# A change to a kernel

A Trainium2 kernel in raw Bass. Each change is traced through the code before it is run; then its result is given, and at the end why.

## The inputs

From the reference program:

~~~python
kernel_name = 'mk_xattn_ffn_d2_seqx_r8_ec6e37'
~~~

The reference program's inputs, by name, type and shape:

~~~text
x: float32 [4, 512, 128]
ctx_1024: float32 [4, 154, 128]
mask_BxS2_if0: int32 [4, 154]
L0_xattn_Wk: float32 [128, 128]
L0_xattn_bk: float32 [128]
L0_xattn_Wv: float32 [128, 128]
L0_xattn_bv: float32 [128]
L0_xattn_Wq: float32 [128, 128]
L0_xattn_bq: float32 [128]
L0_xattn_Woff: float32 [80, 128]
L0_xattn_boff: float32 [80]
L0_xattn_Wo: float32 [128, 128]
L0_xattn_bo: float32 [128]
L0_ffn_gate_w: float32 [32, 128]
L0_ffn_w1: float32 [32, 128, 96]
L0_ffn_w3: float32 [32, 128, 96]
L0_ffn_w2: float32 [32, 96, 128]
L0_ffn_e_bias: float32 [32]
L1_xattn_Wq: float32 [16, 128, 8]
L1_xattn_bq: float32 [16, 8]
L1_xattn_Wk: float32 [16, 128, 8]
L1_xattn_bk: float32 [16, 8]
L1_xattn_Wv: float32 [16, 128, 8]
L1_xattn_bv: float32 [16, 8]
L1_xattn_gamma: float32 [128]
L1_xattn_beta: float32 [128]
L1_ffn_gate_W: float32 [8, 128]
L1_ffn_W_gate: float32 [8, 512, 128]
L1_ffn_W_up: float32 [8, 512, 128]
L1_ffn_W_down: float32 [8, 128, 512]
~~~

## The kernel

This version passes the check below. Parts that the changes do not touch are left out, as marked.

~~~python
import math
from collections import namedtuple
from contextlib import ExitStack
import concourse.bass as bass
from concourse import mybir
F32 = mybir.dt.float32
F32R = mybir.dt.float32r
BF16 = mybir.dt.bfloat16
I32 = mybir.dt.int32
U32 = mybir.dt.uint32
ALU = mybir.AluOpType
ACT = mybir.ActivationFunctionType
AX_X = mybir.AxisListType.X
P = 128
B, S, D = 4, 512, 128
M = 154
H, HD = 16, 8
NK = 5
QT = S // P
GH = 4
NG = H // GH
HK = H * NK
CW = 162
E0, I0, K0 = 32, 96, 4
# ... lines 25 to 29 left out
NT = B * QT
TOKENS = B * S
STEPS = NG * NK
ALL_STEPS = B * STEPS
PREP_SLOTS = 17
OH_LEAD = 2
# ... lines 36 to 41 stand in the diff
PT_BANK = (7, 1)
SHIFT_USES = (("xn0", 0), ("xn0", 1), ("xn0", 2), ("xn1", 0), ("xn0", 3), ("xn1", 1), ("xn1", 2))
# ... lines 44 to 50 left out
POST_USES = ("ctxT", "y", "xnT", "lg", "rank")
T0 = K0 * TOKENS // P + E0
REGION = TOKENS + P
XS_ROWS = E0 * REGION + T0 * P
PAIRS = T0 // 2
# ... lines 56 to 61 stand in the diff
SCALED = [it for it in range(1, SINK - 1) if it + 1 not in SHIFTED]
K1 = 2
# ... lines 64 to 66 left out
GATHERED = [16 * K0 * B] * QT + [0] * 2
SCATTERED = [16 * K0 * NT // 2] * 2 + [0]
# ... lines 69 to 85 left out
SIDE = {}
# ... lines 87 to 107 left out
class Steps:
    def __init__(self, eng, sem):
        self.eng, self.sem, self.n = eng, sem, 0
    def tick(self, ins):
        self.n += 1
        return ins.then_inc(self.sem, 1)
# ... lines 114 to 116 left out
    def link(self, ins):
        self.tick(ins)
        self.settle()
def seq_kernel(nc, a, out):
    ctx = ExitStack()
    with ctx:
        def sb(name, shape, dt=F32, where=ctx):
            return where.enter_context(nc.sbuf_tensor(name, shape, dt))
        def sem(name):
            return ctx.enter_context(nc.semaphore(name))
        PS = ctx.enter_context(nc.psum_tensor("PS", [P, 8, 512], F32))
        index = nc.dram_tensor("index", [2, HK, S], BF16).ap()
        xs = nc.dram_tensor("xs", [XS_ROWS, D], F32).ap()
# ... lines 130 to 133 left out
        pcol = sb("pcol", [P, 8 + GH])
# ... lines 135 to 149 left out
        bcol = sb("bcol", [P, 2])
        wq1 = sb("wq1", [D, NG * P])
# ... lines 152 to 157 stand in the diff
        gw0 = sb("gw0", [D, E0])
        eb0 = sb("eb0", [P, E0])
        gw1 = sb("gw1", [D, E1])
        irow = sb("irow", [P, P])
# ... lines 162 to 166 left out
        cx = sb("cx", [D, B, CW])
        XR = sb("XR", [P, NT, D])
# ... lines 169 to 172 left out
        yrow0 = sb("yrow0", [P, NT, K0], I32)
# ... lines 174 to 176 left out
        efilli = sb("efilli", [1, E0], I32)
        nil = sb("nil", [P, D])
# ... lines 179 to 185 left out
        ssb = lambda name, shape, dt=F32: sb(name, shape, dt, s_ctx)
# ... lines 187 to 209 left out
        ee = ssb("ee", [P, NK, QT * GH])
        coef = ssb("coef", [P, 2, QT * GH, NK, 2])
        sm = ssb("sm", [P, 3, QT * GH])
        ctok = ssb("ctok", [P, QT, D])
        ctxT = ssb("ctxT", [D, S])
        xn1T = ctxT
        rsc = ssb("rsc", [P, QT, E0])
        rbi = ssb("rbi", [P, QT, E0])
        rmx = ssb("rmx", [P, QT, 8])
# ... lines 219 to 228 stand in the diff
        Kbd = ksb("Kbd", [P, B, NG, GH, 160], F32R)
        Kb2 = ksb("Kb2", [P, B, NG, P], F32R)
# ... lines 231 to 234 left out
        p_ctx = ExitStack()
        psb = lambda name, shape, dt=F32: sb(name, shape, dt, p_ctx)
        tn = psb("tn", [P, 4, E0])
        tni = psb("tni", [P, E0], I32)
        tpast = psb("tpast", [P, 2, E0])
        ttab = psb("ttab", [P, 4])
        tabi = psb("tabi", [1, 2, P], I32)
        with ExitStack() as key_ctx:
            ktmp = sb("ktmp", [P, 2 * B, NG // 2, M], F32, key_ctx)
            khi = sb("khi", [P, 2 * B, NG // 2, M], F32R, key_ctx)
        x0 = psb("x0", [P, XB0, D])
        x0h = psb("x0h", [D, 2, 2 * P], F32R)
        x0l = psb("x0l", [D, 2, 2 * P], F32R)
        s0 = psb("s0", [P, 2, 2, I0])
# ... lines 249 to 255 stand in the diff
            w0r = sb("w0r", [D, E0 * 2 * I0], F32, raw_ctx)
        w0l = psb("w0l", [D, E0 * 2 * I0], F32R)
        wd0 = psb("wd0", [I0, E0 * D])
        p_ctx.close()
        a_ctx = kv_ctx
        asb = lambda name, shape, dt=F32: sb(name, shape, dt, a_ctx)
        qf = asb("qf", [P, 2, NG, S], F32R)
# ... lines 263 to 269 stand in the diff
        nmh = asb("nmh", [P, QT, GH], F32R)
        rden = asb("rden", [P, QT, GH])
        att = asb("att", [P, 2, QT, D])
        xn2 = asb("xn2", [P, QT, D])
        pnT = asb("pnT", [D, S])
        xn3T = asb("xn3T", [D, S])
# ... lines 276 to 328 left out
        f_ctx.close()
        names = """consts_in late_in experts0_in consts_made experts0_high experts0_low
# ... lines 331 to 340 stand in the diff
            z_in0 z_in1 z_in2 z_in3
            xg_ps xgh_ready xgl_ready gate_ps upp_ps sg1_ready h1_ready hT1_ps hT1_ready y1_ps yo_ready
# ... lines 343 to 358 left out
        def piece(n, pieces):
            width = E0 * 2 * I0 // pieces
            return slice(n * width, (n + 1) * width)
        def steps():
            for g in range(ALL_STEPS + STEPS + POST_LAST + 1 - STEPS):
                yield g
# ... lines 365 to 371 stand in the diff
            sp.dma_start(XR[:, 0:QT], a["x"][0:1].rearrange("a (t p) d -> p (a t) d", p=P)).then_inc(s["consts_in"], 16)
            consts = [(ident[:], a["ident"]), (wq0[:], a["wq0"]), (bq0[:], a["bq0"]), (bcol[:], a["bcol"]), (cx[:], a["cx"]),
                      (mski[:], a["mask"]),
                      (onerow[:], a["onerow"]), (woff[:], a["woff"]), (pcol[:], a["pcol"]), (jmask[:], a["jmask"]), (locrow[:], a["locrow"]),
                      (wkv[:], a["wkv"]), (bkv[:], a["bkv"]), (vrow[:], a["vrow"]), (vtail[:], a["vtail"])]
            assert len(consts) + 1 == N_CONSTS
            for dst_, src in consts:
                sp.dma_start(dst_, src).then_inc(s["consts_in"], 16)
            late = [(XR[:, QT:], a["x"][1:].rearrange("a (t p) d -> p (a t) d", p=P)), (irow[:], a["irow"]), (upper[:], a["upper"]), (bo[:], a["bo"]), (wo[:], a["wo"]), (gw0[:], a["gw0"]),
# ... lines 381 to 384 left out
            for dst_, src in late:
                sp.dma_start(dst_, src).then_inc(s["late_in"], 16)
            sp.wait_ge(s["consts_made"], 2)
            spare = xs[E0 * REGION:E0 * REGION + E0 * P].rearrange("(c p) d -> p c d", p=P)
            sp.dma_start(spare, nil[:].unsqueeze(1).to_broadcast([P, E0, D])).then_inc(s["fill_out"], 16)
# ... lines 390 to 394 left out
            def spread(g):
# ... lines 396 to 400 left out
                rows = index[b % 2, GH * n:GH * n + GH]
                landed = s["oh_in%d" % (g % SLOTS_OH)]
                sp.dma_start(oh[:, g % SLOTS_OH, 0:GH, :], rows.unsqueeze(0).to_broadcast([P, GH, S])).then_inc(landed, 16)
                sp.dma_start(oh[:, g % SLOTS_OH, GH, :], rows.unsqueeze(0).to_broadcast([P // GH, GH, S])).then_inc(landed, 16)
            store_index(0)
            for g in range(ALL_STEPS):
                b, n = divmod(g, STEPS)
# ... lines 408 to 410 left out
            def load_tile(i):
                if i % 4 == 0:
# ... lines 413 to 419 stand in the diff
            sp.wait_ge(s["fill_out"], 16 * (E0 + 1))
            for j in range(2):
                sp.wait_ge(s["scattered%d" % j], SCATTERED[j])
            sp.wait_ge(s["tables_made"], 2)
            sp.wait_ge(s["kbd_ready"], 2 * B)
# ... lines 425 to 431 left out
            def store_rows(b):
# ... lines 433 to 435 left out
                sp.dma_start(xrows[b * S:(b + 1) * S].rearrange("(t p) d -> p t d", p=P), xn3[:, b % 2]).then_inc(s["xrows_out"], 16)
# ... lines 437 to 442 left out
            sp.wait_ge(s["ot_ps"], B * NG)
            sp.wait_ge(s["ot_ev"], B * NG)
# ... lines 445 to 458 left out
        def _(pool):
            pool.memset(nil[:], 0.0).then_inc(s["consts_made"], 1)
            pool.memset(T2[:], 0.0).then_inc(s["consts_made"], 1)
            pool.memset(rmask[:, QT, :], 0.0).then_inc(s["consts_made"], 1)
            pool.wait_ge(s["consts_in"], 16 * N_CONSTS)
            pool.tensor_copy(jmaskb[:], jmask[:]).then_inc(s["consts_made"], 1)
            c = Steps(pool, s["pool_step"])
            def prep(b, n):
                if n == 0:
                    for i in range(2):
                        if b:
                            pool.wait_ge(s["prep_ps"], prep_use(b - 1, "tab1") + 1)
                        src = cx[:, b, P + i:P + i + 32].unsqueeze(2).to_broadcast([D, 32, GH])
                        pool.tensor_copy(ctail[:, i, :].rearrange("p (r j) -> p r j", j=GH), src).then_inc(s["tails"], 1)
                if n == 3:
                    if b == 0:
                        pool.wait_ge(s["late_in"], 16 * N_LATE)
# ... lines 476 to 481 stand in the diff
                for i, (at, _, ch) in enumerate(table_slots(b, 11, 13)):
                    if n == at:
# ... lines 484 to 487 left out
                        pool.tensor_tensor(tabr, tabf, tt[:, 0, ch], ALU.subtract).then_inc(s["tab_split"], 1)
                        pool.wait_ge(s["tab_split"], 2 * b + i + 1)
                        c.link(pool.tensor_copy(tt[:, 1, ch], tabr))
                        pool.tensor_tensor(tt[:, 2, ch], tabr, tt[:, 1, ch], ALU.subtract).then_inc(s["tab_ready"], 1)
# ... lines 492 to 505 left out
            for g in steps():
# ... lines 507 to 510 left out
                preps, posts = parts(g)
                for b, n in preps:
                    prep(b, n)
                for b, n in posts:
                    if n >= SCATTER_FIRST:
                        scatter_rows(b, n - SCATTER_FIRST)
            for z in (V2d[:], NMp[:]):
                pool.memset(z, 0.0).then_inc(s["zeros_made"], 1)
# ... lines 519 to 525 stand in the diff
                if b:
                    pool.wait_ge(s["x2_ready"], b)
                t = n // 2
                for k in range(n % 2 * 2, n % 2 * 2 + 2):
                    pool.indirect_dma_start(yb[:, b % 2, t, k, :], None, ys[:],
                                            bass.IndirectOffsetOnAxis(ap=yrow0[:, QT * b + t, k:k + 1], axis=0))\
                        .then_inc(s["gathered%d" % t], 16)
            def add_results(b, n):
                y = yb[:, b % 2]
                if n < 2:
                    half = slice(2 * n, 2 * n + 2)
                    for t in (2 * n, 2 * n + 1):
                        pool.wait_ge(s["gathered%d" % t], 16 * K0 * (b + 1))
# ... lines 539 to 541 left out
                else:
                    c.link(pool.tensor_tensor(y[:, :, 0], y[:, :, 0], y[:, :, 1], ALU.add))
                    rows = XR[:, b * QT:(b + 1) * QT]
                    pool.tensor_tensor(rows, rows, y[:, :, 0], ALU.add).then_inc(s["x2_ready"], 1)
            def add_beta(b):
                rows = XR[:, b * QT:(b + 1) * QT]
                pool.wait_ge(s["xn2_ready"], b + 1)
                pool.tensor_tensor(rows, rows, beta[:].unsqueeze(1).to_broadcast([P, QT, D]), ALU.add).then_inc(s["beta_added"], 1)
            def add_attention(b):
                rows = XR[:, b * QT:(b + 1) * QT]
# ... lines 552 to 556 left out
                pool.tensor_tensor(rows, rows, att[:, b % 2], ALU.add).then_inc(s["x3_ready"], 1)
            def split_expert(n):
                high, low, raw = ((wg1h, wg1l, wg1r), (wu1h, wu1l, wu1r))[n // E1]
                cols = slice(n % E1 * F1D, (n % E1 + 1) * F1D)
# ... lines 561 to 602 left out
        def _(act):
            logs = Steps(act, s["act_step"])
            def deviation(nrm, x, n):
                act.wait_ge(s["var" + x], n)
                logs.link(act.activation(nrm.log[:], nrm.var[:], ACT.Ln))
                act.activation(nrm.rstd[:], nrm.log[:], ACT.Exp, scale=-0.5).then_inc(s["rs" + x], 1)
# ... lines 609 to 613 left out
            def prep(b, n):
                rows = XR[:, b * QT:(b + 1) * QT]
                if n == 1:
                    deviation(NA, "0", b + 1)
                if n == 2:
                    norm_apply(NA, rows, xn0, b, "xn0").then_inc(s["xn0_ready"], 1)
# ... lines 620 to 623 left out
                if n == 4:
                    act.wait_ge(s["prep_ps"], prep_turn(b, "qT") + 1)
                    act.activation(qT[:], prep_bank(b, "qT"), ACT.Identity, bias=bcol[:, 0:1]).then_inc(s["prep_read"], 1)
                if n == 6:
# ... lines 628 to 640 stand in the diff
                    act.mul(ctxT[:], PS[:, 0, :], 0.5).then_inc(s["post_read"], 1)
                if n == 13:
                    deviation(NB, "1", b + 1)
                    if b == B - 1:
                        keys(0)
                if n == 14 and b < B - 1:
                    if b >= 2:
                        act.wait_ge(s["scattered%d" % (b % 2)], 16 * QT * K0 * (b // 2))
# ... lines 649 to 652 left out
                if n == 16:
# ... lines 654 to 658 left out
                    act.activation(rsc[:], rsc[:], ACT.Exp, scale=-1.0).then_inc(s["scored"], 1)
# ... lines 660 to 662 left out
            def tail_one_hot(g):
# ... lines 664 to 667 left out
                act.activation(tail, tail, ACT.Relu, bias=pcol[:, 6:7], scale=-1.0).then_inc(s["oh_tail"], 1)
# ... lines 669 to 674 left out
            for g in steps():
# ... lines 676 to 688 left out
                if g > NK and g % NK == 2 and g < ALL_STEPS + NK:
                    q = g // NK - 1
                    act.wait_ge(s["sc_in"], q + 1)
                    act.activation(ee[:], sc[:], ACT.Exp, scale=0.5 * INV_SQRT).then_inc(s["sc_exp"], 1)
                if g + OH_LEAD < ALL_STEPS:
                    tail_one_hot(g + OH_LEAD)
                preps, posts = parts(g)
                for b, n in preps:
                    prep(b, n)
                for b, n in posts:
                    post(b, n)
                if g >= HIGH_FIRST and (g - HIGH_FIRST) % 3 == 0 and (g - HIGH_FIRST) // 3 < HIGH_PIECES:
# ... lines 701 to 714 stand in the diff
                if m >= 2:
                    act.wait_ge(s["gu_ps"], m - 1)
                act.copy(x0h[:, m % 2, :], PS[:, 0, 0:2 * P]).then_inc(s["x0h_ready"], 1)
            def values(b, n):
                kind = KV_KINDS[n]
                bank = PS[:, KV_BANKS[n % 2 if b else 0], :]
# ... lines 721 to 755 left out
                for n in range(len(KV_KINDS)):
                    values(b, n)
# ... lines 758 to 767 stand in the diff
                    if u >= 1:
                        act.wait_ge(s["ot_ps"], u)
                    act.wait_ge(s["s_b"], u + 1)
                    act.activation(Ex[:, 2:4, :], PS[:, 0:2, :], ACT.Exp, scale=INV_SQRT).then_inc(s["e_b"], 1)
                    act.wait_ge(s["s_c"], u + 1)
                    act.activation(Ex2[:], PS[:, 5, :], ACT.Exp, scale=INV_SQRT).then_inc(s["e_c"], 1)
                if part == 1:
                    act.wait_ge(s["s_a"], u + 1)
                    act.activation(Ex[:, 0:2, :], PS[:, 0:2, :], ACT.Exp, scale=INV_SQRT).then_inc(s["e_a"], 1)
                if part == 2:
                    act.wait_ge(s["ot_ps"], u + 1)
                    if u >= 1:
                        act.wait_ge(s["side_ps"], SIDE["ott", (u - 1) // NG, (u - 1) % NG] + 1)
                    act.copy(ots[:], PS[:, 5, :]).then_inc(s["ot_ev"], 1)
            for r in range(FRONT_FIRST, PERIOD * (B - 1) + BACK_LAST + 1):
# ... lines 783 to 786 left out
                for b in range(B):
# ... lines 788 to 790 left out
                    if q == -8:
                        act.wait_ge(s["side_ps"], SIDE["xn2T", b, 0] + 1)
                        act.copy(pnT[:], PS[:, 4, :]).then_inc(s["side_read"], 1)
# ... lines 794 to 799 left out
                    if q == 23:
                        act.wait_ge(s["side_ps"], SIDE["xn3T", b, 0] + 1)
                        act.copy(xn3T[:], PS[:, 4, :]).then_inc(s["side_read"], 1)
# ... lines 803 to 842 left out
        def _(dve):
# ... lines 844 to 862 left out
            c = Steps(dve, s["dve_step"])
            def prep(b, n):
                rows = XR[:, b * QT:(b + 1) * QT]
# ... lines 866 to 895 left out
                if n == 13:
# ... lines 897 to 902 left out
                    dve.tensor_tensor(dxf[:], v0[:], v1[:], ALU.subtract).then_inc(s["index_ready"], 1)
                for i, (at, use, _) in enumerate(table_slots(b, 11, 13)):
                    if n == at:
# ... lines 906 to 913 left out
                        dve.tensor_tensor(t4[:, :, :, 1, :], ps[:, 1], t4[:, :, :, 0, :], ALU.subtract).then_inc(s["tab_f"], 1)
# ... lines 915 to 919 left out
                if n == 15:
                    dve.wait_ge(s["tab_ready"], 2 * b + 1)
                    for p in range(3):
                        last = dve.tensor_tensor(T2[:, b % 2, p].rearrange("p g (h c) -> p g h c", h=GH),
                                                 T1[:, b % 2, p, 1, :].rearrange("p (g h c) -> p g h c", g=NG, h=GH),
                                                 jmaskb[:].unsqueeze(1).unsqueeze(3).to_broadcast([P, NG, GH, 32]), ALU.mult)
                    last.then_inc(s["t2_ready"], 1)
                if n == 16:
                    dve.wait_ge(s["prep_ps"], prep_turn(b, "dxT") + 1)
# ... lines 929 to 934 stand in the diff
                    dve.wait_ge(s["post_ps"], post_use(b, "y") + 1)
                    dve.wait_ge(s["bias_added"], b + 1)
                    dve.tensor_tensor(rows, rows, PS[:, 2, :].rearrange("p (t d) -> p t d", t=QT), ALU.add).then_inc(s["post_read"], 1)
                    dve.wait_ge(s["post_read"], post_use(b, "y") + 1)
# ... lines 939 to 944 stand in the diff
                if n == 14:
                    if b < B - 1:
                        norm_shift(NB, "1", b + 1)
                    else:
                        dve.wait_ge(s["scattered%d" % (b % 2)], 16 * QT * K0 * (b // 2))
                        norm_apply(NB, rows, xn1[:, b % 2], "1", b + 1).then_inc(s["xn1_ready"], 1)
                if n == 17:
                    dve.wait_ge(s["scored"], b + 1)
                    c.link(dve.tensor_tensor(rbi[:], rsc[:], eb0[:].unsqueeze(1).to_broadcast([P, QT, E0]), ALU.add))
# ... lines 954 to 963 left out
                if n == 20:
                    with nc.allow_low_precision("sums of zeros and ones, at most one"):
                        dve.reduce_sum(rmask[:, 0:QT, :], roh[:].rearrange("p t k e -> p t e k"), AX_X).then_inc(s["mask_ready"], 1)
# ... lines 967 to 973 left out
                if n == 23:
# ... lines 975 to 977 left out
                    dve.tensor_tensor(efill[:], efill[:], rank[:, QT, :], ALU.add).then_inc(s["post_read"], 1)
                    if b == B - 1:
                        dve.wait_ge(s["post_read"], post_use(b, "rank") + 1)
                        dve.tensor_copy(efilli[:], efill[0:1]).then_inc(s["tables_made"], 1)
                    c.link(dve.tensor_tensor(rtmp[:], roh[:], rpos[:].unsqueeze(2).to_broadcast([P, QT, K0, E0]), ALU.mult))
                    mine = slice(b * QT, (b + 1) * QT)
# ... lines 984 to 1006 left out
            def combine(q):
                b, g = divmod(q, NG)
                dve.wait_ge(s["vw_ready"], q + 1)
                if g == 0 and b:
                    dve.wait_ge(s["post_ps"], post_use(b - 1, "ctxT") + 1)
                dve.reduce_sum(ctok[:, :, g * GH * HD:(g + 1) * GH * HD],
                               vv[:, q % 3].rearrange("p (t j) c k s -> p t (j c) (k s)", t=QT), AX_X).then_inc(s["comb_done"], 1)
            for n in FIRST_DVE:
                prep(0, n)
            def one_hot(g):
# ... lines 1017 to 1019 left out
                dve.tensor_scalar(main, main, pcol[:, 0:1], None, ALU.is_equal).then_inc(s["oh_main"], 1)
            for g in range(OH_LEAD):
                one_hot(g)
            for g in steps():
# ... lines 1024 to 1043 left out
                    combine(B * NG - 1)
                preps, posts = parts(g)
                for b, n in preps:
# ... lines 1047 to 1062 stand in the diff
            c.link(dve.reduce_sum(ttab[:, 0:1], tpast[:, 1, :], AX_X))
            c.tick(dve.tensor_scalar(ttab[:, 1:2], ttab[:, 3:4], float(E0 - 1), None, ALU.min))
            c.tick(dve.scalar_tensor_tensor(out=ttab[:, 0:1], in0=pcol[:, 0:1], scalar=float(P), in1=ttab[:, 0:1], op0=ALU.mult, op1=ALU.add))
            c.settle()
            dve.sem_inc(s["table_ready"], 1)
            dve.wait_ge(s["columns_turned"], 1)
            dve.tensor_copy(tabi[:], PS[0:1, 1, 0:2 * P].rearrange("p (v i) -> p v i", v=2)).then_inc(s["tables_made"], 1)
            ids = chosen[:].rearrange("p t k -> p (t k)")
# ... lines 1071 to 1087 stand in the diff
                if n // 2 == 0:
                    c.link(dve.tensor_tensor(tsel[:, part], ids[:, part].unsqueeze(2).to_broadcast(shape),
                                             irow[:, 0:E0].unsqueeze(1).to_broadcast(shape), ALU.is_equal))
                if n // 2 == 1:
                    c.link(dve.tensor_tensor(tsel[:, part], tsel[:, part], skip.unsqueeze(1).to_broadcast(shape), ALU.mult))
# ... lines 1093 to 1099 stand in the diff
                    dve.wait_ge(s["gu_ps"], m - 1)
                dve.tensor_tensor(x0l[:, m % 2, :], PS[:, 0, 0:2 * P], x0h[:, m % 2, :].bitcast(F32), ALU.subtract).then_inc(s["x0l_ready"], 1)
# ... lines 1102 to 1120 left out
            for t in range(QT):
                if t == 0:
                    dve.wait_ge(s["zeros_made"], 2)
                dve.wait_ge(s["gathered%d" % t], 16 * K0)
# ... lines 1125 to 1130 left out
            def maxima(b, j):
                for n, (kind, g, t) in enumerate(MAX_UNITS):
# ... lines 1133 to 1136 left out
                    dve.wait_ge(s["mx_ps"], u + 1)
                    if kind == "turn":
                        q = qf[:, b % 2, g, :]
                        dve.tensor_tensor(q, q.bitcast(F32), PS[:, bank, :], ALU.add).then_inc(s["mx_used"], 1)
                        continue
                    src = PS[:, bank:bank + 2, :].rearrange("p a (j m) -> p (a j) m", j=2)[:, :, 0:M]
                    dve.reduce_max(nmx[:, t, :], src, AX_X).then_inc(s["mx_used"], 1)
                    if t == QT - 1:
                        dve.wait_ge(s["mx_used"], u + 1)
# ... lines 1146 to 1148 left out
                        dve.scalar_tensor_tensor(out=nm[:, :, :, 25], in0=nmx[:], scalar=-1.0, in1=nmh[:].bitcast(F32),
                                                 op0=ALU.mult, op1=ALU.subtract).then_inc(s["nm_ready"], 1)
# ... lines 1151 to 1161 stand in the diff
                    dve.wait_ge(s["x3_ready"], b - 1)
                pt = PS[:, 4, :].rearrange("p (t j c) -> p t j c", t=QT, j=GH)
                c.link(dve.reciprocal(rden[:], pt[:, :, :, HD]))
                av = att[:, b % 2, :, g * GH * HD:(g + 1) * GH * HD].rearrange("p t (j c) -> p t j c", j=GH)
                for t in range(QT):
                    last = dve.tensor_tensor(av[:, t], pt[:, t, :, 0:HD], rden[:, t, :].unsqueeze(2).to_broadcast([P, GH, HD]), ALU.mult)
                last.then_inc(s["side_read"], 1)
            for r in range(FRONT_FIRST, PERIOD * (B - 1) + BACK_LAST + 1):
# ... lines 1170 to 1179 left out
                for b in range(B):
                    q = r - PERIOD * b
                    rows = XR[:, b * QT:(b + 1) * QT]
# ... lines 1183 to 1185 left out
                    if q == -9:
                        if b:
                            dve.wait_ge(s["side_read"], SIDE["xn2T", b - 1, 0] + 1)
                        norm_apply(NA, rows, xn2, "2", b + 1).then_inc(s["xn2_ready"], 1)
                    if q == 13:
                        dve.wait_ge(s["side_read"], SIDE["ott", b, NG - 1] + 1)
# ... lines 1192 to 1276 left out
            ntile, start = tcnt[:, 0, :], tcnt[:, 1, :]
# ... lines 1278 to 1342 left out
            for i in range(B):
                dve.wait_ge(s["z_in%d" % i], 16 * K1)
                for k in range(K1):
                    for t in range(QT):
                        row = i * QT + t
# ... lines 1348 to 1353 left out
        def _(pe):
# ... lines 1355 to 1358 left out
            def prep(b, n):
# ... lines 1360 to 1382 left out
                for at, use, ch in table_slots(b, 10, 12):
                    if n == at:
# ... lines 1385 to 1388 left out
                        for i in range(2):
                            rows = ctail[:, i, :] if ch else cx[:, b, i:i + P]
# ... lines 1391 to 1401 left out
                    last.then_inc(s["prep_ps"], 1)
            def keys(i):
# ... lines 1404 to 1414 stand in the diff
                if n == 9:
                    pe.wait_ge(s["comb_done"], NG * (b + 1))
# ... lines 1417 to 1419 left out
                if n == 10:
                    if b == 0:
                        pe.wait_ge(s["late_in"], 16 * N_LATE)
                    pe.wait_ge(s["post_read"], post_use(b, "ctxT") + 1)
# ... lines 1424 to 1441 left out
                if n == 22:
                    pe.wait_ge(s["mask_ready"], b + 1)
                    if b == 0:
                        pe.wait_ge(s["consts_made"], 7)
                    pe.matmul(PS[:, 3, P:P + (QT + 1) * E0], upperb[:], rmask[:].rearrange("p t e -> p (t e)"), start=True, stop=False,
                              skip_group_check=True)
                    for t in range(QT):
                        o = PS[:, 3, P + (t + 1) * E0:P + (QT + 1) * E0].rearrange("p (t e) -> p t e", e=E0)
                        last = pe.matmul(o, onesb[:], rmask[:, t:t + 1, :].to_broadcast([P, QT - t, E0]), start=False,
# ... lines 1451 to 1457 stand in the diff
                slot = g % SLOTS_OH
                o = PS[:, 5 + g % 2, :]
# ... lines 1460 to 1484 left out
            for g in steps():
# ... lines 1486 to 1489 left out
                preps, posts = parts(g)
                for b, n in preps:
                    prep(b, n)
                for b, n in posts:
                    post(b, n)
            pe.wait_ge(s["table_ready"], 1)
# ... lines 1496 to 1502 stand in the diff
            pe.wait_ge(s["experts0_low"], LOW_PIECES)
            def turn_pair(m):
# ... lines 1505 to 1523 left out
            pe.wait_ge(s["k_ev"], 2 * B)
            def experts_of(m):
                _, e = nc.values_load_multi_w_load_instructions(tabi[0:1, 1, 2 * m:2 * m + 4], [mybir.EngineType.PE], min_val=0, max_val=E0 - 1)
# ... lines 1527 to 1573 left out
            def side(*use):
                if SIDE[use]:
                    pe.wait_ge(s["side_read"], SIDE[use])
            def maxima(b, j):
                for n, (kind, g, t) in enumerate(MAX_UNITS):
# ... lines 1579 to 1582 left out
                    if n == 0:
                        pe.wait_ge(s["kbd_ready"], 2 * (b + 1))
                    if u >= 2:
                        pe.wait_ge(s["mx_used"], u - 1)
                    elif u == 0:
                        pe.wait_ge(s["v_ev"], 2 * B)
                    if kind == "turn":
                        pe.wait_ge(s["nm_ready"], NG * b + g + 1)
# ... lines 1591 to 1597 stand in the diff
                                             start=True, stop=True)
                    last.then_inc(s["mx_ps"], 1)
            def turn_output(b, g):
                side("ott", b, g)
                pe.wait_ge(s["ot_ev"], NG * b + g + 1)
# ... lines 1603 to 1605 left out
            def scores(b, g, part):
                u = NG * b + g
                q = qf[:, b % 2, g, :]
                if part == 0:
                    pe.wait_ge(s["mx_used"], N_MAX * b + MAX_UNITS.index(("turn", g, 0)) + 1)
                    if u == 0:
                        pe.wait_ge(s["k_ev"], 2 * B)
                    if u:
                        pe.wait_ge(s["ot_ev"], u)
                    for h in range(2, 4):
                        last = pe.matmul(PS[:, h - 2, :], Kbd[:, b, g, h, 0:P], q, start=True, stop=True)
                    last.then_inc(s["s_b"], 1)
                    pe.matmul(PS[:, 5, :], Kb2[:, b, g, :], q, start=True, stop=True).then_inc(s["s_c"], 1)
                if part == 1:
                    pe.wait_ge(s["e_b"], u + 1)
                    for h in range(2):
                        last = pe.matmul(PS[:, h, :], Kbd[:, b, g, h, 0:P], q, start=True, stop=True)
                    last.then_inc(s["s_a"], 1)
                if part == 2:
                    pe.wait_ge(s["e_a"], u + 1)
                    pe.wait_ge(s["e_c"], u + 1)
# ... lines 1627 to 1630 left out
                    last.then_inc(s["ot_ps"], 1)
# ... lines 1632 to 1698 left out
            cols = []
# ... lines 1700 to 1742 left out
def _layout(x, ctx_1024, mask_BxS2_if0, **w):
# ... lines 1744 to 1767 left out
    a["irow"] = np.tile(np.arange(P, dtype=f), (P, 1))
# ... lines 1769 to 1824 left out
~~~

## The check

Each version is built for the chip and then run in the instruction-level simulator with its race detector on. The run must end, and the outputs must be finite and agree with the reference within bounds. A version can fail by a data race, a semaphore race, a deadlock, NaN or inf, wrong values, a read of memory that it has not written, or a refusal by the build. The simulator fills memory that was never written with NaN and refuses most reads of bytes that still belong to an earlier tile.

## Change 1, to the kernel above

~~~diff
--- before.py
+++ after.py
@@ -36,6 +36,8 @@
 SCATTER_FIRST = 24
 POST_SLOTS = {9: [9], 10: [10], 11: [11], 12: [13], 13: [14], 14: [15], 15: [16], 16: [17], 17: [19], 18: [20], 19: [21, 22],
               20: [23], 21: [24], 22: [25], 23: [26], 24: [27]}
+SOON_SLOTS = {9: [9], 10: [10], 11: [11], 12: [13, 14], 13: [15], 14: [16], 15: [17], 16: [19], 17: [20, 21, 22], 18: [23],
+              19: [24], 20: [25], 21: [26], 22: [27]}
 POST_LAST = max(POST_SLOTS)
 HIGH_FIRST, HIGH_PIECES, LOW_PIECES = 44, 8, 4
 SLOTS_OH = 5
@@ -56,6 +58,7 @@
 XPAIRS, YPAIRS = 6, 3
 KV_EVERY, KV_FIRST = 3, 1
 KV_BANKS = (7, 5)
+KEY_BANKS = (7, 5, 6, 4)
 KV_KINDS = ("values", "tail_values")
 XB0, YB0 = 12, 6
 SHIFTED = (0, 1, 7, 13, 19)
@@ -152,6 +155,7 @@
         wk1 = sb("wk1", [D, NG * P])
         wv1 = sb("wv1", [D, NG * P])
         bqk1 = sb("bqk1", [P, 2, NG])
+        bmask = sb("bmask", [P, 2, NG])
         bv1 = sb("bv1", [1, NG * P])
         gamma = sb("gamma", [P, D])
         beta = sb("beta", [P, D])
@@ -219,10 +223,10 @@
         rix = ssb("rix", [P, QT, 8], U32)
         rif = ssb("rif", [P, QT, 8])
         roh = ssb("roh", [P, QT, K0, E0])
-        rtmp = ssb("rtmp", [P, QT, K0, E0])
+        rtmp = ctxT.rearrange("p (t k e) -> p t k e", t=QT, k=K0)
         rmask = ssb("rmask", [P, QT + 1, E0], BF16)
         rsum = ssb("rsum", [P, 2, QT])
-        rpos = ssb("rpos", [P, QT, E0])
+        rpos = rbi
         s_ctx.close()
         kv_ctx = ExitStack()
         ksb = lambda name, shape, dt=F32: sb(name, shape, dt, kv_ctx)
@@ -249,7 +253,7 @@
         h0 = psb("h0", [P, 2, 2, I0])
         hT0 = psb("hT0", [I0, 2, 2 * P])
         y0 = psb("y0", [P, YB0, D])
-        tbelow = psb("tbelow", [P, 2, E0, E0], BF16)
+        tscan = psb("tscan", [P, 3, 2 * E0])
         tsel = psb("tsel", [P, NT * K0, E0])
         w0h = psb("w0h", [D, E0 * 2 * I0], F32R)
         with ExitStack() as raw_ctx:
@@ -263,7 +267,6 @@
         Ex = asb("Ex", [P, GH, S])
         yb = asb("yb", [P, 2, QT, K0, D])
         qhi = asb("qhi", [P, 2, S], F32R)
-        qtmp = asb("qtmp", [P, 2, S])
         Ex2 = asb("Ex2", [P, S])
         ots = asb("ots", [P, S])
         nmx = asb("nmx", [P, QT, GH])
@@ -331,10 +334,10 @@
             var0 rs0 shifts_ready xn0_ready bias_added tails prep_ps prep_read index_ready index_out tab_f tab_split tab_ready
             t2_ready oh_in0 oh_in1 oh_in2 oh_in3 oh_in4 oh_tail oh_main g_ps g_ev pt_ps pt_used vv_used sc_in sc_exp
             coef_ready vw_ready comb_done post_ps post_read var1 rs1 xn1_ready scored mask_ready rows_made
-            tables_made fill_out yrows_made table_ready columns_turned tile_in0 tile_in1 tile_in2 tile_in3 tile_in4 tile_in5
+            tables_made fill_out k_high table_ready columns_turned tile_in0 tile_in1 tile_in2 tile_in3 tile_in4 tile_in5
             x0_ps x0h_ready x0l_ready gu_ps s0_ready h0_ready hT0_ps hT0_ready y0_ps y0_ready tile_out0 tile_out1 tile_out2
             zeros_made tailsp k_ps k_ev v_ps v_ev kbd_ready gathered0 gathered1 gathered2 gathered3 gathered4 gathered5 scattered0 scattered1 scattered2 x2_ready var2 rs2 xn2_ready side_ps side_read
-            qf_ready mx_ps mx_used nm_ready s_a s_b s_c e_a e_b e_c ot_ps ot_ev
+            q_high mx_ps mx_used nm_ready s_a s_b s_c e_a e_b e_c ot_ps ot_ev
             vara rsa att_normed att_scaled beta_added x3_ready var3 rs3 xn3_ready xrows_out
             pool_step dve_step act_step x_sum out_in
             expert_in experts1_split picked ranked tiles_made lanes_made owners_made tile_table_ps tile_table_made
@@ -365,7 +368,7 @@
         def parts(g):
             b, n = divmod(g, STEPS)
             preps = [(b + 1, n)] if b + 1 < B and n < PREP_SLOTS else []
-            posts = [(b - d, part) for d in (2, 1) if 0 <= b - d < B for part in POST_SLOTS.get(n + STEPS * (d - 1), ())]
+            posts = [(b - d, part) for d in (2, 1) if 0 <= b - d < B for part in (SOON_SLOTS if b - d == B - 2 else POST_SLOTS).get(n + STEPS * (d - 1), ())]
             return preps, posts
         @block.sync
         def _(sp):
@@ -413,7 +416,7 @@
                     _, rows4[:] = nc.values_load_multi_w_load_instructions(tabi[0:1, 0, i:i + 4], [mybir.EngineType.SP], min_val=0, max_val=XS_ROWS - P)
                 sp.dma_start(x0[:, i % XB0, :], xs[bass.ds(rows4[i % 4], P)]).then_inc(s["tile_in%d" % (i % XB0 // 2)], 16)
             sp.wait_ge(s["tables_made"], 1)
-            for e in range(0, E0 // 2, 4):
+            for e in range(0, E0, 4):
                 _, rows = nc.values_load_multi_w_load_instructions(efilli[0:1, e:e + 4], [mybir.EngineType.SP], min_val=0, max_val=XS_ROWS - P)
                 for row in rows:
                     sp.dma_start(xs[bass.ds(row, P)], nil[:]).then_inc(s["fill_out"], 16)
@@ -476,6 +479,8 @@
                         pool.tensor_copy(irowb[:], irow[:]).then_inc(s["consts_made"], 1)
                         pool.tensor_copy(upperb[:], upper[:]).then_inc(s["consts_made"], 1)
                         pool.memset(onesb[:], 1.0).then_inc(s["consts_made"], 1)
+                        for i in range(2):
+                            pool.tensor_scalar(bmask[:, i], bqk1[:, i], pcol[:, 3 + i:4 + i], None, ALU.mult).then_inc(s["consts_made"], 1)
                     pool.wait_ge(s["xn0_ready"], b + 1)
                     rows = XR[:, b * QT:(b + 1) * QT]
                     pool.tensor_tensor(rows, rows, bo[:].unsqueeze(1).to_broadcast([P, QT, D]), ALU.add).then_inc(s["bias_added"], 1)
@@ -519,7 +524,7 @@
             for b in range(B):
                 pool.tensor_copy(ctailp[:, b].rearrange("p (j r) -> p j r", j=GH),
                                  cx[:, b, P + 1:P + 33].unsqueeze(1).to_broadcast([D, GH, 32])).then_inc(s["tailsp"], 1)
-            pool.wait_ge(s["yrows_made"], 1)
+            pool.wait_ge(s["tables_made"], 3)
             for j in range(YB0 // 2):
                 pool.wait_ge(s["tile_out%d" % j], 16 * (PAIRS // YPAIRS))
             def gather_results(b, n):
@@ -628,13 +633,22 @@
                     act.wait_ge(s["prep_ps"], prep_turn(b, "off") + 1)
                     act.activation(v0[:], prep_bank(b, "off")[0:HK], ACT.Identity, bias=bcol[0:HK, 1:2]).then_inc(s["prep_read"], 1)
             def keys(i):
+                if i == 0:
+                    act.wait_ge(s["consts_made"], 9)
                 act.wait_ge(s["k_ps"], i + 1)
                 for j in range(2):
                     g = 2 * (i % 2) + j
-                    src, bias = PS[:, KV_BANKS[i % 2], j * 256:j * 256 + M], bqk1[:, 1, g:g + 1]
-                    act.activation(ktmp[:, i, j, :], src, ACT.Identity, bias=bias)
-                    last = act.activation(khi[:, i, j, :], src, ACT.Identity, bias=bias)
-                last.then_inc(s["k_ev"], 1)
+                    last = act.activation(khi[:, i, j, :], PS[:, KEY_BANKS[i % 4], j * 256:j * 256 + M], ACT.Identity,
+                                          bias=bmask[:, 1, g:g + 1], scale=pcol[:, 4:5])
+                last.then_inc(s["k_high"], 1)
+            def bands(i):
+                b, gs_ = i // 2, slice(i % 2 * 2, i % 2 * 2 + 2)
+                act.wait_ge(s["k_ev"], i + 1)
+                for j in range(GH):
+                    mine = pcol[:, 8 + j:9 + j]
+                    act.mul(Kbd[:, b, gs_, j, 0:M], ktmp[:, i], mine)
+                    last = act.mul(Kb2[:, b, gs_, 32 * j:32 * j + M - P], ktmp[:, i, :, P:M], mine)
+                last.then_inc(s["kbd_ready"], 1)
             def post(b, n):
                 if n == 9:
                     act.wait_ge(s["post_ps"], post_use(b, "ctxT") + 1)
@@ -701,14 +715,11 @@
                     cols = piece((g - HIGH_FIRST) // 3, HIGH_PIECES)
                     act.wait_ge(s["experts0_in"], 32)
                     act.copy(w0h[:, cols], w0r[:, cols]).then_inc(s["experts0_high"], 1)
-            keys(3)
-            act.wait_ge(s["tables_made"], 1)
-            for e in range(E0 // 2, E0, 4):
-                _, rows = nc.values_load_multi_w_load_instructions(efilli[0:1, e:e + 4], [mybir.EngineType.Activation], min_val=0,
-                                                                   max_val=XS_ROWS - P)
-                for row in rows:
-                    act.dma_start(xs[bass.ds(row, P)], nil[:]).then_inc(s["fill_out"], 16)
-                keys((e - E0 // 2) // 4 + 4)
+            for i in range(3, 2 * B):
+                keys(i)
+                bands(i - 3)
+            for i in range(2 * B - 3, 2 * B):
+                bands(i)
             act.preload_act_table_set("silu_and_others")
             def high_pair(m):
                 act.wait_ge(s["x0_ps"], m + 1)
@@ -758,10 +769,12 @@
             def query(b, g):
                 u = NG * b + g
                 act.wait_ge(s["side_ps"], SIDE["q", b, g] + 1)
-                if u >= 2:
-                    act.wait_ge(s["qf_ready"], u - 1)
-                act.activation(qtmp[:, u % 2, :], PS[:, 4, :], ACT.Identity, bias=bqk1[:, 0, g:g + 1])
-                act.activation(qhi[:, u % 2, :], PS[:, 4, :], ACT.Identity, bias=bqk1[:, 0, g:g + 1]).then_inc(s["side_read"], 1)
+                if u == 0:
+                    act.wait_ge(s["consts_made"], 9)
+                else:
+                    act.wait_ge(s["side_read"], SIDE["q", (u - 1) // NG, (u - 1) % NG] + 1)
+                act.activation(qhi[:, u % 2, :], PS[:, 4, :], ACT.Identity, bias=bmask[:, 0, g:g + 1], scale=pcol[:, 3:4])\
+                   .then_inc(s["q_high"], 1)
             def exponentials(b, g, part):
                 u = NG * b + g
                 if part == 0:
@@ -929,6 +942,13 @@
                     dve.tensor_copy(dxg[:, b % 2].rearrange("p g k (t h) -> p (g k) t h", t=QT),
                                     prep_bank(b, "dxT")[:, 0:QT * HK].rearrange("p (t n h) -> p n t h", t=QT, n=NG * NK)).then_inc(s["prep_read"], 1)
                     dve.wait_ge(s["prep_read"], prep_use(b, "dxT") + 1)
+            def join_keys(i):
+                dve.wait_ge(s["k_high"], i + 1)
+                for j in range(2):
+                    g = 2 * (i % 2) + j
+                    last = dve.scalar_tensor_tensor(out=ktmp[:, i, j, :], in0=PS[:, KEY_BANKS[i % 4], j * 256:j * 256 + M],
+                                                    scalar=bqk1[:, 1, g:g + 1], in1=khi[:, i, j, :].bitcast(F32), op0=ALU.add, op1=ALU.add)
+                last.then_inc(s["k_ev"], 1)
             def post(b, n):
                 rows = XR[:, b * QT:(b + 1) * QT]
                 if n == 11:
@@ -939,6 +959,9 @@
                     norm_stats(c, NB, rows, "var1")
                 if b == B - 1 and n in (10, 15):
                     dve.wait_ge(s["experts0_high"], HIGH_PIECES)
+                    if n == 15:
+                        dve.memset(Kb2[:].bitcast(F32), 0.0)
+                        join_keys(0)
                     for i in range(2):
                         cols = piece((n == 15) * 2 + i, LOW_PIECES)
                         dve.tensor_tensor(w0l[:, cols], w0r[:, cols], w0h[:, cols].bitcast(F32), ALU.subtract).then_inc(s["experts0_low"], 1)
@@ -1047,16 +1070,18 @@
                     prep(b, n)
                 for b, n in posts:
                     post(b, n)
-            ntile, skip, ends = tn[:, 1, :], tn[:, 2, :], tn[:, 3, :]
-            c.tick(dve.tensor_tensor(tbelow[:, 0], irow[:, 0:E0].unsqueeze(1).to_broadcast([P, E0, E0]),
-                                     irow[:, 0:E0].unsqueeze(2).to_broadcast([P, E0, E0]), ALU.is_le))
+            for i in range(1, 4):
+                join_keys(i)
+            ntile, skip, ends = tscan[:, 0, E0:], tn[:, 2, :], tn[:, 3, :]
+            c.tick(dve.memset(tscan[:, :, 0:E0], 0.0))
             c.link(dve.tensor_tensor(tn[:, 0, :], efill[:], ebase[:], ALU.subtract))
             c.link(dve.tensor_scalar(tni[:], tn[:, 0, :], float(P - 1), None, ALU.add))
             c.link(dve.tensor_scalar(tni[:], tni[:], 7, None, ALU.logical_shift_right))
             c.link(dve.tensor_copy(ntile, tni[:]))
             c.tick(dve.tensor_scalar(skip, ntile, -float(P), float(REGION), ALU.mult, ALU.add))
-            c.link(dve.tensor_tensor(tbelow[:, 1], tbelow[:, 0], ntile.unsqueeze(1).to_broadcast([P, E0, E0]), ALU.mult))
-            c.link(dve.reduce_sum(ends, tbelow[:, 1], AX_X))
+            for n, (src, dst_) in enumerate(((0, 1), (1, 2), (2, 1), (1, 2), (2, 1))):
+                c.link(dve.tensor_tensor(tscan[:, dst_, E0:], tscan[:, src, E0:], tscan[:, src, E0 - (1 << n):2 * E0 - (1 << n)], ALU.add))
+            c.link(dve.tensor_copy(ends, tscan[:, 1, E0:]))
             c.link(dve.tensor_scalar(tpast[:, 0, :], ends, pcol[:, 0:1], None, ALU.is_le))
             c.link(dve.tensor_tensor(tpast[:, 1, :], tpast[:, 0, :], skip, ALU.mult))
             c.tick(dve.reduce_sum(ttab[:, 3:4], tpast[:, 0, :], AX_X))
@@ -1071,17 +1096,8 @@
             back = rowf[:].rearrange("p t k -> p (t k)")
             c.link(dve.tensor_tensor(ends, ends, ntile, ALU.subtract))
             c.link(dve.scalar_tensor_tensor(out=skip, in0=ends, scalar=-float(P), in1=ebase[:], op0=ALU.mult, op1=ALU.add))
-            c.link(dve.memset(Kb2[:].bitcast(F32), 0.0))
-            for i in range(2 * B):
-                b, gs_ = i // 2, slice(i % 2 * 2, i % 2 * 2 + 2)
-                band = lambda cols: pcol[:, 8:8 + GH].unsqueeze(1).unsqueeze(3).to_broadcast([P, 2, GH, cols])
-                dve.wait_ge(s["k_ev"], i + 1)
-                c.link(dve.scalar_tensor_tensor(out=ktmp[:, i], in0=khi[:, i].bitcast(F32), scalar=pcol[:, 4:5], in1=ktmp[:, i],
-                                                op0=ALU.mult, op1=ALU.add))
-                dve.tensor_tensor(Kbd[:, b, gs_, :, 0:M], ktmp[:, i].unsqueeze(2).to_broadcast([P, 2, GH, M]), band(M), ALU.mult)
-                dve.tensor_tensor(Kb2[:, b, gs_, :].rearrange("p g (j m) -> p g j m", j=GH)[:, :, :, 0:M - P],
-                                  ktmp[:, i, :, P:M].unsqueeze(2).to_broadcast([P, 2, GH, M - P]), band(M - P), ALU.mult)\
-                   .then_inc(s["kbd_ready"], 1)
+            for i in range(4, 2 * B):
+                join_keys(i)
             def result_rows(n):
                 part = slice(n % 2 * (NT * K0 // 2), (n % 2 + 1) * (NT * K0 // 2))
                 shape = [P, NT * K0 // 2, E0]
@@ -1093,7 +1109,7 @@
                 if n // 2 == 2:
                     c.link(dve.reduce_sum(ids[:, part], tsel[:, part], AX_X))
                 if n == 5:
-                    dve.tensor_tensor(yrow0[:].rearrange("p t k -> p (t k)"), back, ids, ALU.subtract).then_inc(s["yrows_made"], 1)
+                    dve.tensor_tensor(yrow0[:].rearrange("p t k -> p (t k)"), back, ids, ALU.subtract).then_inc(s["tables_made"], 1)
             def low_pair(m):
                 dve.wait_ge(s["x0h_ready"], m + 1)
                 if m >= 2:
@@ -1151,11 +1167,11 @@
                         dve.wait_ge(s["nm_ready"], NG * b + g + 1)
             def split_query(b, g):
                 u = NG * b + g
-                dve.wait_ge(s["side_read"], SIDE["q", b, g] + 1)
+                dve.wait_ge(s["q_high"], u + 1)
                 if b >= 2:
                     dve.wait_ge(s["s_a"], NG * (b - 2) + g + 1)
-                dve.scalar_tensor_tensor(out=qf[:, b % 2, g, :], in0=qhi[:, u % 2, :].bitcast(F32), scalar=pcol[:, 3:4],
-                                         in1=qtmp[:, u % 2, :], op0=ALU.mult, op1=ALU.add).then_inc(s["qf_ready"], 1)
+                dve.scalar_tensor_tensor(out=qf[:, b % 2, g, :], in0=PS[:, 4, :], scalar=bqk1[:, 0, g:g + 1],
+                                         in1=qhi[:, u % 2, :].bitcast(F32), op0=ALU.add, op1=ALU.add).then_inc(s["side_read"], 1)
             def outputs(b, g):
                 dve.wait_ge(s["side_ps"], SIDE["ott", b, g] + 1)
                 if g == 0 and b >= 2:
@@ -1404,11 +1420,11 @@
                 b, n = divmod(i, 2)
                 if i == 0:
                     pe.wait_ge(s["vv_used"], ALL_STEPS)
-                if i >= 2:
-                    pe.wait_ge(s["k_ev"], i - 1)
+                if i >= 4:
+                    pe.wait_ge(s["k_ev"], i - 3)
                 for j in range(2):
                     g = 2 * n + j
-                    last = pe.matmul(PS[:, KV_BANKS[i % 2], j * 256:j * 256 + M], wk1[:, g * P:(g + 1) * P], cx[:, b, 1:1 + M],
+                    last = pe.matmul(PS[:, KEY_BANKS[i % 4], j * 256:j * 256 + M], wk1[:, g * P:(g + 1) * P], cx[:, b, 1:1 + M],
                                      start=True, stop=True)
                 last.then_inc(s["k_ps"], 1)
             def post(b, n):
@@ -1451,7 +1467,7 @@
                                          stop=(t == QT - 1), skip_group_check=True)
                     last.then_inc(s["post_ps"], 1)
                     if b == B - 1:
-                        for i in (3, 4, 5):
+                        for i in (3, 4):
                             keys(i)
             def sample(g):
                 b, n = divmod(g, STEPS)
@@ -1496,7 +1512,7 @@
             for v in range(2):
                 last = pe.transpose(PS[0:1, 1, v * P:(v + 1) * P], ttab[:, v:v + 1], ident[:])
             last.then_inc(s["columns_turned"], 1)
-            for i in (6, 7):
+            for i in (5, 6, 7):
                 keys(i)
             pe.wait_ge(s["tables_made"], 2)
             pe.wait_ge(s["experts0_high"], HIGH_PIECES)
@@ -1591,7 +1607,7 @@
                         for t in range(QT):
                             last = pe.transpose(PS[:, bank, t * P:(t + 1) * P], NMp[:, g % 2, t, :], ident[:])
                     else:
-                        pe.wait_ge(s["qf_ready"], NG * b + g + 1)
+                        pe.wait_ge(s["side_read"], SIDE["q", b, g] + 1)
                         for i in range(2):
                             o = PS[:, bank + i, :].rearrange("p (j m) -> p j m", j=2)[:, :, 0:M]
                             last = pe.matmul(o, qf[:, b % 2, g, t * P:(t + 1) * P], Kbd[:, b, g, 2 * i:2 * i + 2, 0:M],
~~~

### Trace

1. Hunks in order.
 - SOON_SLOTS gives batch B-2 earlier post slots. KEY_BANKS (7,5,6,4) is new.
 - bmask is added (32 bytes). rtmp aliases ctxT and rpos aliases rbi.
 - tbelow (4096 bytes) becomes tscan (768 bytes). qtmp is dropped.
 - Semaphores: yrows_made becomes tables_made 3, qf_ready goes, k_high and q_high arrive.
 - SP fills all 32 experts' tails.
 - Pool writes bmask with consts_made 8 and 9.
 - ACT: keys writes only khi; the new bands writes Kbd and Kb2; query writes only qhi.
 - DVE: join_keys writes ktmp, the Kb2 memset moves into post 15, a scan replaces the triangular sum, and split_query reads bank 4.
 - PE: keys waits four back, and keys(5) moves after the column turn.

2. consts_made: nil, T2, rmask, jmaskb, irowb, upperb and onesb make 7, then the two bmask writes make 9. `act.wait_ge(s["consts_made"], 9)` fits. bqk1 is covered by `pool.wait_ge(s["late_in"], 16 * N_LATE)` printed just ahead, and DVE inherits that through k_high. Closed.

3. Key arithmetic. Old: ktmp = khi*pcol4 + (src+bias). New: khi = pcol4*src + bias*pcol4, then src + bias + khi. For a mask of 0 or -1 these agree. An ACTIVATE takes per-partition scale and bias, and join_keys has one PSUM tensor input, so both are legal.

4. Deadlock among keys?
 - PE keys(3) and keys(4) end post 22; keys(4) needs k_ev 1.
 - DVE join_keys(0) sits in post 15 and needs k_high 1, from ACT part 13.
 - DVE joins 1 to 3 need k_high 4, hence ACT keys(3), which needs only k_ps 4.
 - ACT runs keys(3), bands(0), keys(4), bands(1), keys(5), bands(2), keys(6), bands(3), keys(7), bands(4), then bands(5) to (7).
 - keys(5) needs PE after table_ready, which DVE reaches after join 3. PE keys(7) needs k_ev 4, already given by then. Joins 4 to 7 follow.
 No cycle.

5. Bank reuse: keys(4) on bank 7 waits k_ev 1, which follows DVE's read and, through k_high, ACT's read. keys(7) on bank 4 waits k_ev 4, freed by join 3. Closed for the key banks themselves. What used bank 4 in prep is left out.

6. Fill count: one spare fill plus 32 experts gives 33, matching `16 * (E0 + 1)`. tables_made rises only on DVE, in order: efilli, tabi, yrow0. Waits 1, 2 and 3 match.

7. Scan: pads are zero in 0:32 of each row. Shifts 1, 2, 4, 8, 16 read from column 31, 30, 28, 24, 16. The last destination is row 1, copied to ends. This is an inclusive prefix sum, as the is_le table gave.

8. Aliases. rtmp over ctxT: xn1T is read by PE before scored, and DVE's product follows scored. ACT writes ctxT for the next batch after comb_done, whose last combine follows the exponent at step 2 of the next period, later than part 23 at step 0. rbi and rpos are both DVE buffers as far as printed. SOON_SLOTS keeps parts in rising order on every engine.

9. Where does tscan lie? After key_ctx closes, x0 takes the address of ktmp; the wait `sp.wait_ge(s["kbd_ready"], 2 * B)` before tile loads reflects this overlap. From that address:
 - ktmp: 8*2*154*4 = 9856 bytes, 0 to 9856.
 - khi: 9856 to 19712. khi[:, 7] starts at 9856 + 7*1232 = 18480.
 - x0 12*512 = 6144; x0h to 8192; x0l to 10240; s0 (2*2*96*4 = 1536) to 11776; h0 to 13312; hT0 to 15360; y0 (6*512) to 18432.
 - tscan: 18432 to 19200.
 All sizes are multiples of 32, so padding adds nothing. tscan lies over the last 48 bytes of khi[:, 6] and over khi[:, 7]. tbelow began at the same byte, so only lifetimes matter.

10. Lifetimes. The scan and the copy to ends finish before `dve.sem_inc(s["table_ready"], 1)`. PE issues keys(5), (6), (7) after table_ready, so ACT's khi[6] and khi[7] writes come after the scan. That part is ordered.

11. But ntile has moved: it was `tn[:, 1, :]`, outside the key area, and is now `tscan[:, 0, E0:]`, bytes 18560 to 18688, inside khi[:, 7, 0] (18480 to 19096). It is read once more after the turn:
 `c.link(dve.tensor_tensor(ends, ends, ntile, ALU.subtract))`
 This stands after `dve.wait_ge(s["columns_turned"], 1)` and the tabi copy.

12. Does any wait hold ACT's keys(7) behind that read? keys(7) waits `k_ps` 8. PE keys(7) waits `k_ev` >= 4, met by join_keys(3), before the table work. On ACT the nearest preceding wait is bands(3), also k_ev 4. The first DVE signal after the read is join_keys(4), k_ev 5, which ACT consumes in bands(4), after keys(7). PE's `pe.wait_ge(s["tables_made"], 2)` stands after keys(7), and tabi precedes the read anyway. The ACT table wait on tables_made was removed, and would not have covered it.

13. So after columns_turned, DVE's read and the chain PE keys(7), ACT write of khi[:, 7] run with nothing between them. In practice DVE probably reads first, as ACT has keys and bands to do, but the order rests on timing only. Overwritten counts would also corrupt skip, and with it yrow0.

14. tsel now starts at 19200, also over khi[:, 7]. It is written in result_rows, after join_keys(7), which waited k_high 8, has read khi; before it DVE waits in low_pair for x0h_ready, which ACT raises only after bands(7) has waited k_ev 8. This one is ordered.

15. Remaining places. Query: ACT reads bank 4, q_high, DVE reads, side_read; PE's next side use waits side_read, so one use is open at a time. The placement of split_query in the loop is left out. w0h moves down 3328 bytes while the sampling buffers shrink by 2560; their total is left out, so no sum can be formed.

16. Ranking: the unordered ntile read against khi[:, 7] follows from printed sizes and waits, and is unordered on every schedule. Wrong values would need the unlikely late read. The forecast is that the race detector reports it.

Verdict before the run: it fails with a data race (chance of passing: 10 in 100).

### Result

The version failed with a data race.

~~~text
RaceCondition: Single-core race (core 0)
WRITE(khi) without proper synchronization with prior op READ(tscan) which is DVE instruction #624, but this WRITE is only synchronized with DVE instructions through #622.
Prior Instruction I-6704 : DVE TensorTensor out=[dt.float32@tn_set+96:[[128, 128], [1, 32]]] in=[dt.float32@tn_set+96:[[128, 128], [1, 32]], dt.float32@tscan_set+32:[[192, 128], [1, 32]]] op=AluOpType.subtract  update:S[dve_step]++1
Current Instruction I-4249 : ACT Activation wait:S[k_ps]>=8 out=[dt.float32r@khi_set+2156:[[2464, 128], [1, 154]]] in=[dt.float32@PS_set+2048:[[4096, 128], [1, 154]], dt.float32@bmask_set+6:[[8, 128], [1, 1]], dt.float32@pcol_set+4:[[12, 128], [1, 1]], 0] func=ActivationFunctionType.Identity 
~~~

## Trying a fix

Steps 11 to 13 hold: DVE #624 is the `ends` minus `ntile` read of `tscan`, and ACT's `k_ps` 8 write is `keys(7)` into `khi[:, 7]`, covered through #622 only. One repair is to finish that read before `table_ready`; moving it needs no new wait or space.

~~~diff
--- before.py
+++ after.py
@@ -1089,4 +1089,5 @@
             c.tick(dve.tensor_scalar(ttab[:, 1:2], ttab[:, 3:4], float(E0 - 1), None, ALU.min))
             c.tick(dve.scalar_tensor_tensor(out=ttab[:, 0:1], in0=pcol[:, 0:1], scalar=float(P), in1=ttab[:, 0:1], op0=ALU.mult, op1=ALU.add))
+            c.tick(dve.tensor_tensor(ends, ends, ntile, ALU.subtract))
             c.settle()
             dve.sem_inc(s["table_ready"], 1)
@@ -1095,5 +1096,4 @@
             ids = chosen[:].rearrange("p t k -> p (t k)")
             back = rowf[:].rearrange("p t k -> p (t k)")
-            c.link(dve.tensor_tensor(ends, ends, ntile, ALU.subtract))
             c.link(dve.scalar_tensor_tensor(out=skip, in0=ends, scalar=-float(P), in1=ebase[:], op0=ALU.mult, op1=ALU.add))
             for i in range(4, 2 * B):
~~~

The last `tscan` read is now settled before `table_ready`, which PE awaits before `keys(5)` to `keys(7)`, so ACT's writes to `khi` follow it through `k_ps`. The comparison that needs inclusive `ends` is already linked, and the `dve_step` count stays equal. No space or new wait is added. The remaining risk is a hidden second fault in the later bands, the query path or the moved buffers, whose left-out placements cannot be checked. Chance of passing: 80 in 100.

The patched version passed the check.

The pass confirms that the early subtract leaves `ends`, `skip` and `yrow0` right and that the check finds no second fault; nothing was run on a chip. The patch cures the fault: the last read of `tscan` is settled before `table_ready`. The body of `settle` stands in left-out lines, so that it waits for the ticked subtract is taken from its name and its use, and the pass agrees with it. PE's column turn now waits for that subtract, which before stood after the wait for `columns_turned`, beside PE's `keys(5)` to `keys(7)`. Restoring `ntile` to `tn[:, 1, :]`, which no printed line of the new version uses, with the counts also copied into `tscan[:, 0, E0:]` for the scan, would be another mend, untested.

## Why change 1 failed

The Trainium skill's architecture page gives the rule: the engines run in parallel and synchronize only through semaphores. Before the change `ntile` was `tn[:, 1, :]`, declared ahead of `key_ctx`, and that placement protected the same late subtract. A chip has the same gap: if DVE ran late, `ends`, `skip` and `yrow0` would be corrupt (not run).

The trace in hindsight. The forecast was right. Steps 9, 11 and 12 decided it, and they hold: the byte map, the second use of `ntile`, and the chain through `k_ps` 8, in which no wait covers a DVE signal given after the read. Recounted: 18432 for `tscan`, 18480 for `khi[:, 7]`, `k_ev` 4 for PE's `keys(7)`, 33 fills, shifts from columns 31, 30, 28, 24 and 16. Step 3's "mask of 0 or -1" and step 8's `xn1T` reads rest on left-out lines, as does step 15's `split_query` placement. The patched version's pass settles, for the simulator, the doubts over aliases, the fill count and bank reuse. Step 13's "DVE probably reads first" remains, for a chip, a guess about timing (not run).

To carry over. When a value that outlives its first use moves from a buffer of its own into one that reuses a closed scope's bytes, map both in bytes and check that every last read is ordered before each late write under the old name.
